# A change to a kernel

A Trainium2 kernel in Tile for eight cores. Each change is traced through the code before it is run; then its result is given, and at the end why.

## The inputs

From the reference program:

~~~python
kernel_name = 'mk_decoder_postln_d1_seqx_r4_ecc4c3'
~~~

The reference program's inputs, by name, type and shape, before any split over the cores:

~~~text
x: bfloat16 [32, 256, 256]
ctx_1024: bfloat16 [32, 120, 256]
fside_1xSxS2_0: bfloat16 [1, 256, 120]
L0_attn_Wq: bfloat16 [256, 256]
L0_attn_Wk: bfloat16 [16, 256]
L0_attn_Wv: bfloat16 [16, 256]
L0_xattn_W1: bfloat16 [256, 256]
L0_xattn_b1: bfloat16 [256]
L0_xattn_W2: bfloat16 [256, 256]
L0_xattn_b2: bfloat16 [256]
L0_ffn_Wg: bfloat16 [8, 256]
L0_ffn_W1: bfloat16 [8, 1024, 256]
L0_ffn_b1: bfloat16 [8, 1024]
L0_ffn_Wo: bfloat16 [256, 512]
L0_ffn_bo: bfloat16 [256]
~~~

## The kernel

This version passes the check below.

~~~python
import concourse.bass as bass
import concourse.tile as tile
from concourse import mybir
BF = mybir.dt.bfloat16
F32 = mybir.dt.float32
ALU = mybir.AluOpType
ACTF = mybir.ActivationFunctionType
AX = mybir.AxisListType
ALL = [list(range(8))]
GROUPS = [[0, 1], [2, 3]]
TGS = [2 * len(bs) for bs in GROUPS]
NVS = [2 * t + 7 for t in TGS]
GOF = {b: (g, 2 * i) for g, bs in enumerate(GROUPS) for i, b in enumerate(bs)}
MESH = ("core_a", "core_b", "hbm")
def input_shard_spec():
    return {
        "x": (MESH, None, None),
        "ctx_1024": (MESH, None, None),
        "L0_ffn_W1": (MESH, None, None),
        "L0_ffn_b1": (MESH, None),
    }
def kernel(tc, ins, outs):
    nc = tc.nc
    x, ctxd, fside = ins["x"], ins["ctx_1024"], ins["fside_1xSxS2_0"]
    out = outs[0]
    from contextlib import ExitStack
    with ExitStack() as es:
        cp = es.enter_context(tc.sbuf_pool(name="cp", bufs=1))
        wp = es.enter_context(tc.sbuf_pool(name="wp", bufs=2))
        sp = es.enter_context(tc.sbuf_pool(name="sp", bufs=4))
        pbig = es.enter_context(tc.psum_pool(name="pbig", bufs=2))
        po = es.enter_context(tc.psum_pool(name="po", bufs=1))
        pm = es.enter_context(tc.psum_pool(name="pm", bufs=2))
        x_n = [cp.tile([128, 2, 256], BF, name=f"x_n{b}") for b in range(4)]
        for b in range(4):
            nc.sync.dma_start(out=x_n[b][:], in_=x[b].rearrange("(t p) d -> p t d", p=128))
        wq_n = cp.tile([128, 2, 256], BF, name="wq_n")
        nc.scalar.dma_start(out=wq_n[:], in_=ins["L0_attn_Wq"].rearrange("(t p) d -> p t d", p=128))
        wkv_n = cp.tile([32, 256], BF, name="wkv_n")
        nc.scalar.dma_start(out=wkv_n[0:16, :], in_=ins["L0_attn_Wk"][:, :])
        nc.scalar.dma_start(out=wkv_n[16:32, :], in_=ins["L0_attn_Wv"][:, :])
        w1x = cp.tile([128, 2, 256], BF, name="w1x")
        nc.sync.dma_start(out=w1x[:], in_=ins["L0_xattn_W1"].rearrange("(t p) d -> p t d", p=128))
        w2x = cp.tile([128, 2, 256], BF, name="w2x")
        nc.sync.dma_start(out=w2x[:], in_=ins["L0_xattn_W2"].rearrange("(t p) d -> p t d", p=128))
        ctx_n = cp.tile([120, 4, 256], BF, name="ctx_n")
        nc.sync.dma_start(out=ctx_n[:], in_=ctxd.rearrange("b j d -> j b d"))
        fs = cp.tile([128, 2, 120], BF, name="fs")
        nc.sync.dma_start(out=fs[:], in_=fside[0].rearrange("(t p) j -> p t j", p=128))
        w1f = cp.tile([128, 8, 256], BF, name="w1f")
        nc.sync.dma_start(out=w1f[:], in_=ins["L0_ffn_W1"][0].rearrange("(k p) d -> p k d", p=128))
        wo_n = cp.tile([128, 2, 512], BF, name="wo_n")
        nc.sync.dma_start(out=wo_n[:], in_=ins["L0_ffn_Wo"].rearrange("(t p) d -> p t d", p=128))
        wg_n = cp.tile([8, 256], BF, name="wg_n")
        nc.sync.dma_start(out=wg_n[:], in_=ins["L0_ffn_Wg"][:, :])
        b1x = cp.tile([128, 2], BF, name="b1x")
        b2x = cp.tile([128, 2], BF, name="b2x")
        with nc.allow_non_contiguous_dma(reason="bias columns"):
            nc.sync.dma_start(out=b1x[:], in_=ins["L0_xattn_b1"].rearrange("(t p) -> p t", p=128))
            nc.sync.dma_start(out=b2x[:], in_=ins["L0_xattn_b2"].rearrange("(t p) -> p t", p=128))
        bo_b = cp.tile([128, 256], BF, name="bo_b")
        nc.sync.dma_start(out=bo_b[:], in_=ins["L0_ffn_bo"][:].partition_broadcast(128))
        idf = cp.tile([128, 128], F32, name="idf")
        nc.gpsimd.memset(idf[:], 0.0)
        nc.gpsimd.affine_select(out=idf[:], in_=idf[:], pattern=[[-1, 128]], compare_op=ALU.not_equal,
                                fill=1.0, base=0, channel_multiplier=1)
        ident = cp.tile([128, 128], BF, name="ident")
        nc.vector.tensor_copy(ident[:], idf[:])
        negh = cp.tile([128, 8], F32, name="negh")
        nc.gpsimd.memset(negh[:], -0.5)
        upper = cp.tile([128, 128], BF, name="upper")
        nc.gpsimd.memset(upper[:], 1.0)
        nc.gpsimd.affine_select(out=upper[:], in_=upper[:], pattern=[[1, 128]], compare_op=ALU.is_gt,
                                fill=0.0, base=0, channel_multiplier=-1)
        ones = cp.tile([128, 128], BF, name="ones")
        nc.gpsimd.memset(ones[:], 1.0)
        one8 = cp.tile([128, 8], F32, name="one8")
        nc.gpsimd.memset(one8[:], 1.0)
        iota8 = cp.tile([128, 8], F32, name="iota8")
        nc.gpsimd.iota(iota8[:], pattern=[[1, 8]], base=0, channel_multiplier=0,
                       allow_small_or_imprecise_dtypes=True)
        iotat = cp.tile([1, max(NVS)], F32, name="iotat")
        nc.gpsimd.iota(iotat[:], pattern=[[128, max(NVS)]], base=0, channel_multiplier=0,
                       allow_small_or_imprecise_dtypes=True)
        xg = [cp.tile([128, NVS[g], 256], BF, name=f"xg{g}") for g in range(2)]
        nc.gpsimd.memset(xg[1][:], 0.0)
        Xs = [nc.dram_tensor(f"Xs{g}", [NVS[g] * 128, 256], BF).ap() for g in range(2)]
        Ys = [nc.dram_tensor(f"Ys{g}", [NVS[g] * 128, 512], BF).ap() for g in range(2)]
        xg = [cp.tile([128, NVS[g], 256], BF, name=f"xg{g}") for g in range(2)]
        def T(dst, src):
            nc.tensor.transpose(dst, src, ident[0:src.shape[0], 0:src.shape[0]])
        wqT = cp.tile([128, 2, 256], BF, name="wqT")
        p = pm.tile([128, 2, 256], BF, name="p_t", tag="m")
        for kt in range(2):
            for mt in range(2):
                T(p[:, kt, mt * 128:(mt + 1) * 128], wq_n[:, mt, kt * 128:(kt + 1) * 128])
        nc.scalar.copy(wqT[:], p[:])
        wvT = cp.tile([128, 2, 16], BF, name="wvT")
        wkz = cp.tile([128, 2, 2, 4, 32], BF, name="wkz")
        nc.vector.memset(wkz[:], 0.0)
        p = pm.tile([128, 2, 32], BF, name="p_t", tag="m")
        for kt in range(2):
            T(p[:, kt, :], wkv_n[:, kt * 128:(kt + 1) * 128])
        nc.vector.tensor_copy(wvT[:], p[:, :, 16:32])
        for e in range(2):
            for kt in range(2):
                nc.vector.tensor_copy(wkz[:, kt, e, :, 16 * e:16 * e + 16],
                                      p[:, kt, 0:16].unsqueeze(1).to_broadcast([128, 4, 16]))
        xT = [cp.tile([128, 2, 256], BF, name=f"xT{b}") for b in range(4)]
        qT = [cp.tile([128, 2, 256], BF, name=f"qT{b}") for b in range(4)]
        kT = [cp.tile([128, 2, 256], BF, name=f"kT{b}") for b in range(4)]
        va = [cp.tile([128, 2, 17], BF, name=f"va{b}") for b in range(4)]
        def qkv(b):
            p = pm.tile([128, 2, 256], BF, name="p_t", tag="m")
            for kt in range(2):
                for t in range(2):
                    T(p[:, kt, t * 128:(t + 1) * 128], x_n[b][:, t, kt * 128:(kt + 1) * 128])
            nc.vector.tensor_copy(xT[b][:], p[:])
            yield
            p = pm.tile([128, 2, 256], F32, name="p_t", tag="m")
            for mt in range(2):
                for kt in range(2):
                    nc.tensor.matmul(p[:, mt, :], wqT[:, kt, mt * 128:(mt + 1) * 128], xT[b][:, kt, :],
                                     start=kt == 0, stop=kt == 1)
            nc.scalar.copy(qT[b][:], p[:])
            yield
            p = pm.tile([128, 2, 256], F32, name="p_t", tag="m")
            for e in range(2):
                for kt in range(2):
                    nc.tensor.matmul(p[:, e, :], wkz[:, kt, e].rearrange("p a b -> p (a b)"), xT[b][:, kt, :],
                                     start=kt == 0, stop=kt == 1)
            nc.vector.tensor_copy(kT[b][:], p[:])
            nc.vector.memset(va[b][:, :, 16:17], 1.0)
            yield
            p = pm.tile([128, 2, 16], F32, name="p_t", tag="m")
            for t in range(2):
                for kt in range(2):
                    nc.tensor.matmul(p[:, t, :], xT[b][:, kt, t * 128:(t + 1) * 128], wvT[:, kt, :],
                                     start=kt == 0, stop=kt == 1)
            nc.vector.tensor_copy(va[b][:, :, 0:16], p[:])
        def ln(z, outp, last=None):
            st = sp.tile([128, 2, 6], F32, name="st")
            mv = sp.tile([128, 2, 2], F32, name="mv")
            for t in range(2):
                nc.vector.bn_stats(st[:, t, :], z[:, t, :])
                nc.vector.bn_aggr(mv[:, t, :], st[:, t, :])
            rs = sp.tile([128, 2], F32, name="rs")
            ve = sp.tile([128, 2], F32, name="ve")
            nc.vector.tensor_scalar(ve[:], mv[:, :, 1], 1e-5, None, ALU.add)
            nc.gpsimd.tensor_tensor(rs[:], ve[:], negh[:, 0:2], ALU.pow)
            n = 256 if last is None else 255
            for t in range(2):
                nc.vector.tensor_scalar(outp[:, t, 0:n], z[:, t, 0:n], mv[:, t, 0:1], rs[:, t:t + 1],
                                        ALU.subtract, ALU.mult)
            if last is not None:
                for t in range(2):
                    nc.gpsimd.tensor_scalar(last[:, t:t + 1], z[:, t, 255:256], mv[:, t, 0:1], rs[:, t:t + 1],
                                            ALU.subtract, ALU.mult)
        x1 = [cp.tile([128, 2, 256], BF, name=f"x1_{b}") for b in range(4)]
        def attention(b):
            o = [po.tile([128, 16, 17], F32, name=f"o{t}", tag=f"o{t}") for t in range(2)]
            def pv(hg, Ps):
                for hh in range(4):
                    for t in range(2):
                        for kt in range(2):
                            nc.tensor.matmul(o[t][:, hg * 4 + hh, :], Ps[kt][:, hh, t * 128:(t + 1) * 128],
                                             va[b][:, kt, :], start=kt == 0, stop=kt == 1)
            prev = None
            for hg in range(4):
                mt, g0 = hg // 2, 2 * (hg % 2)
                Ps = []
                for kt in range(2):
                    s = pbig.tile([128, 4, 256], F32, name="s", tag="big")
                    for e in range(2):
                        for gi in range(2):
                            r = 32 * (g0 + gi)
                            nc.tensor.matmul(s[:, 2 * gi + e, :],
                                             kT[b][r:r + 32, e, kt * 128:(kt + 1) * 128],
                                             qT[b][r:r + 32, mt, :], start=True, stop=True)
                    P = wp.tile([128, 4, 256], BF, name="P", bufs=4)
                    nc.scalar.activation(P[:], s[:], ACTF.Exp, scale=0.25)
                    Ps.append(P)
                    yield
                if prev is not None:
                    pv(hg - 1, prev)
                prev = Ps
            yield
            pv(3, prev)
            yield
            z = wp.tile([128, 2, 256], F32, name="z1")
            for t in range(2):
                r = sp.tile([128, 16], F32, name="r16")
                nc.vector.reciprocal(r[:], o[t][:, :, 16])
                nc.vector.tensor_tensor(z[:, t, :].rearrange("p (h d) -> p h d", d=16), o[t][:, :, 0:16],
                                        r[:].unsqueeze(2).to_broadcast([128, 16, 16]), ALU.mult)
                nc.gpsimd.tensor_tensor(z[:, t, :], z[:, t, :], x_n[b][:, t, :], ALU.add)
            yield
            ln(z, x1[b])
        G = cp.tile([128, 2, 480], BF, name="G")
        mb = cp.tile([128, 4, 2, 120], F32, name="mb")
        def xprep():
            w2T = cp.tile([128, 2, 256], BF, name="w2T")
            p = pm.tile([128, 2, 256], BF, name="p_t", tag="m")
            for kt in range(2):
                for mt in range(2):
                    T(p[:, kt, mt * 128:(mt + 1) * 128], w2x[:, mt, kt * 128:(kt + 1) * 128])
            nc.vector.tensor_copy(w2T[:], p[:])
            yield
            wcT = cp.tile([128, 2, 256], BF, name="wcT")
            p = pm.tile([128, 2, 256], F32, name="p_t", tag="m")
            for it in range(2):
                for m in range(2):
                    nc.tensor.matmul(p[:, it, :], w1x[:, m, it * 128:(it + 1) * 128], w2T[:, m, :],
                                     start=m == 0, stop=m == 1)
            nc.vector.tensor_copy(wcT[:], p[:])
            yield
            wc = cp.tile([128, 2, 256], BF, name="wc")
            p = pm.tile([128, 2, 256], F32, name="p_t", tag="m")
            for ot in range(2):
                for m in range(2):
                    nc.tensor.matmul(p[:, ot, :], w2T[:, m, ot * 128:(ot + 1) * 128], w1x[:, m, :],
                                     start=m == 0, stop=m == 1)
            nc.vector.tensor_copy(wc[:], p[:])
            yield
            bc = cp.tile([128, 2], F32, name="bc")
            p = pm.tile([128, 2], F32, name="p_t", tag="m")
            for ot in range(2):
                for m in range(2):
                    nc.tensor.matmul(p[:, ot:ot + 1], w2T[:, m, ot * 128:(ot + 1) * 128], b1x[:, m:m + 1],
                                     start=m == 0, stop=m == 1)
            nc.vector.tensor_tensor(bc[:], p[:], b2x[:], ALU.add)
            bcr = cp.tile([128, 2, 128], BF, name="bcr")
            nc.vector.tensor_copy(bcr[:], bc[:].unsqueeze(2).to_broadcast([128, 2, 128]))
            yield
            ctxT = cp.tile([128, 2, 480], BF, name="ctxT")
            for kt in range(2):
                p = pm.tile([128, 480], BF, name="p_t", tag="m")
                for b in range(4):
                    T(p[:, b * 120:(b + 1) * 120], ctx_n[:, b, kt * 128:(kt + 1) * 128])
                nc.vector.tensor_copy(ctxT[:, kt, :], p[:])
            yield
            kpT = cp.tile([128, 2, 480], BF, name="kpT")
            for ot in range(2):
                p = pm.tile([128, 480], F32, name="p_t", tag="m")
                for kt in range(2):
                    nc.tensor.matmul(p[:], wcT[:, kt, ot * 128:(ot + 1) * 128], ctxT[:, kt, :],
                                     start=kt == 0, stop=kt == 1)
                nc.vector.tensor_scalar(kpT[:, ot, :], p[:], bc[:, ot:ot + 1], None, ALU.add)
            yield
            for it in range(2):
                p = pm.tile([128, 480], F32, name="p_t", tag="m")
                for ot in range(2):
                    nc.tensor.matmul(p[:], wc[:, ot, it * 128:(it + 1) * 128], kpT[:, ot, :],
                                     start=ot == 0, stop=ot == 1)
                nc.vector.tensor_scalar(G[:, it, :], p[:], 1.0 / 16, None, ALU.mult)
            yield
            p = pm.tile([128, 4, 120], F32, name="p_t", tag="m")
            for ot in range(2):
                nc.tensor.matmul(p[:].rearrange("p b j -> p (b j)"), bcr[:, ot, :], kpT[:, ot, :],
                                 start=ot == 0, stop=ot == 1)
            for t in range(2):
                nc.vector.scalar_tensor_tensor(mb[:, :, t, :], p[:], 1.0 / 16,
                                               fs[:, t, :].unsqueeze(1).to_broadcast([128, 4, 120]),
                                               ALU.mult, ALU.add)
        wall = cp.tile([128, 8, 2048], BF, name="wall")
        wgT = cp.tile([128, 2, 8], BF, name="wgT")
        woT = cp.tile([128, 4, 256], BF, name="woT")
        def fprep():
            w1c = cp.tile([128, 8, 256], BF, name="w1c")
            nc.gpsimd.tensor_tensor(w1c[:], w1f[:], w1f[:, :, 255:256].to_broadcast([128, 8, 256]), ALU.subtract)
            mine = cp.tile([128, 2, 1024], BF, name="mine")
            for kt in range(2):
                p = pm.tile([128, 8, 128], BF, name="p_t", tag="m")
                for k in range(8):
                    T(p[:, k, :], w1c[:, k, kt * 128:(kt + 1) * 128])
                nc.vector.tensor_copy(mine[:, kt, :], p[:].rearrange("p a b -> p (a b)"))
                yield
            nc.sync.dma_start(out=mine[127:128, 1, :], in_=ins["L0_ffn_b1"][:, :])
            with tc.collective(replica_groups=ALL, shared_outs=[wall[:]], sems=1) as cc:
                (recv,) = cc.sems
                inc = cc.remote_dma_broadcast_einops(wall[:], mine[:].rearrange("p a b -> p (a b)"),
                                                     remote_sem=recv, repeat="R p f -> S p R f")
                cc.wait_inc(recv, inc, acquire=[wall[:]])
            yield
            wgc = cp.tile([8, 256], BF, name="wgc")
            nc.vector.tensor_tensor(wgc[:], wg_n[:], wg_n[:, 255:256].to_broadcast([8, 256]), ALU.subtract)
            p = pm.tile([128, 2, 8], BF, name="p_t", tag="m")
            for kt in range(2):
                T(p[:, kt, :], wgc[:, kt * 128:(kt + 1) * 128])
            nc.vector.tensor_copy(wgT[:], p[:])
            yield
            p = pm.tile([128, 4, 256], BF, name="p_t", tag="m")
            for k in range(4):
                for t in range(2):
                    T(p[:, k, t * 128:(t + 1) * 128], wo_n[:, t, k * 128:(k + 1) * 128])
            nc.vector.tensor_copy(woT[:], p[:])
        def transpose_tokens(dst, src):
            p = pm.tile([128, 2, 256], BF, name="p_t", tag="m")
            for kt in range(2):
                for t in range(2):
                    T(p[:, kt, t * 128:(t + 1) * 128], src[:, t, kt * 128:(kt + 1) * 128])
            nc.vector.tensor_copy(dst[:], p[:])
        xs = [cp.tile([128, 2, 256], BF, name=f"xs{b}") for b in range(4)]
        l255 = [cp.tile([128, 2], F32, name=f"l255_{b}") for b in range(4)]
        for b in range(4):
            nc.gpsimd.memset(xs[b][:, :, 255:256], 1.0)
        def xattn(b):
            x1T = wp.tile([128, 2, 256], BF, name="x1T")
            transpose_tokens(x1T, x1[b])
            p = pm.tile([128, 2, 120], F32, name="p_t", tag="m")
            for t in range(2):
                for kt in range(2):
                    nc.tensor.matmul(p[:, t, :], x1T[:, kt, t * 128:(t + 1) * 128],
                                     G[:, kt, b * 120:(b + 1) * 120], start=kt == 0, stop=kt == 1)
            yield
            s2 = wp.tile([128, 2, 120], F32, name="s2")
            nc.vector.tensor_tensor(s2[:], p[:], mb[:, b], ALU.add)
            nm = sp.tile([128, 2], F32, name="nm")
            nc.vector.tensor_reduce(nm[:], s2[:], axis=AX.X, op=ALU.max, negate=True)
            P2 = wp.tile([128, 2, 120], BF, name="P2")
            sm = sp.tile([128, 2], F32, name="sm")
            for t in range(2):
                nc.scalar.activation(P2[:, t, :], s2[:, t, :], ACTF.Exp, bias=nm[:, t:t + 1],
                                     accum_out=sm[:, t:t + 1])
            yield
            rm = sp.tile([128, 2], F32, name="rm")
            nc.vector.reciprocal(rm[:], sm[:])
            pt = pm.tile([120, 2, 128], BF, name="p_t", tag="m")
            for t in range(2):
                T(pt[:, t, :], P2[:, t, :])
            P2T = wp.tile([120, 2, 128], BF, name="P2T")
            nc.vector.tensor_copy(P2T[:], pt[:])
            yield
            p = pm.tile([128, 2, 256], F32, name="p_t", tag="m")
            for t in range(2):
                nc.tensor.matmul(p[:, t, :], P2T[:, t, :], ctx_n[:, b, :], start=True, stop=True)
            yield
            z = wp.tile([128, 2, 256], F32, name="z2")
            for t in range(2):
                nc.vector.scalar_tensor_tensor(z[:, t, :], p[:, t, :], rm[:, t:t + 1], x1[b][:, t, :],
                                               ALU.mult, ALU.add)
            xsT = wp.tile([128, 2, 256], BF, name="xsT")
            ln(z, xs[b], last=l255[b])
            yield
            transpose_tokens(xsT, xs[b])
            yield
            gate(b, xsT)
        x2b = [cp.tile([128, 2, 256], F32, name=f"x2b{b}") for b in range(4)]
        m8 = [cp.tile([128, TGS[g], 8], F32, name=f"m8_{g}") for g in range(2)]
        mi = [cp.tile([128, TGS[g], 8], mybir.dt.uint32, name=f"mi{g}") for g in range(2)]
        wts = [cp.tile([128, TGS[g], 2], F32, name=f"wts{g}") for g in range(2)]
        posi = [cp.tile([128, 2, TGS[g]], mybir.dt.uint32, name=f"posi{g}") for g in range(2)]
        emap = [cp.tile([1, NVS[g]], mybir.dt.int32, name=f"emap{g}") for g in range(2)]
        def gate(b, xsT):
            g, t0 = GOF[b]
            p = pm.tile([128, 2, 8], F32, name="p_t", tag="m")
            for t in range(2):
                for kt in range(2):
                    nc.tensor.matmul(p[:, t, :], xsT[:, kt, t * 128:(t + 1) * 128], wgT[:, kt, :],
                                     start=kt == 0, stop=kt == 1)
            lg = sp.tile([128, 2, 8], F32, name="lg")
            nc.vector.tensor_copy(lg[:], p[:])
            for t in range(2):
                nc.vector.max(m8[g][:, t0 + t, :], lg[:, t, :])
                nc.vector.max_index(mi[g][:, t0 + t, :], m8[g][:, t0 + t, :], lg[:, t, :])
        def route(g):
            TG, NV = TGS[g], NVS[g]
            fi = sp.tile([128, 2, TG], F32, name="fi")
            nc.vector.tensor_copy(fi[:], mi[g][:, :, 0:2].rearrange("p t k -> p k t"))
            oh = wp.tile([128, 2 * TG, 8], BF, name="oh")
            nc.vector.tensor_tensor(oh[:], iota8[:].unsqueeze(1).to_broadcast([128, 2 * TG, 8]),
                                    fi[:].rearrange("p k t -> p (k t)").unsqueeze(2).to_broadcast([128, 2 * TG, 8]),
                                    ALU.is_equal)
            ohs = wp.tile([128, TG, 8], BF, name="ohs")
            nc.vector.tensor_tensor(ohs[:], oh[:, 0:TG, :], oh[:, TG:2 * TG, :], ALU.add)
            p = pm.tile([128, TG + 1, 8], F32, name="p_t", tag="m")
            nc.tensor.matmul(p[:, 0:TG, :].rearrange("p a b -> p (a b)"), upper[:],
                             ohs[:].rearrange("p a b -> p (a b)"),
                             start=True, stop=False, skip_group_check=True)
            for t in range(TG):
                nc.tensor.matmul(p[:, t + 1:, :], ones[:], ohs[:, t:t + 1, :].to_broadcast([128, TG - t, 8]),
                                 start=False, stop=t == TG - 1, skip_group_check=True)
            c0 = sp.tile([128, 8], F32, name="c0")
            nc.vector.tensor_scalar(c0[:], p[:, TG, :], 63.5, 1073741824.0, ALU.add, ALU.add)
            cnt = sp.tile([128, 8], F32, name="cnt")
            nc.vector.tensor_scalar(cnt[:], c0[:], -1073741824.0, None, ALU.add)
            inc = sp.tile([128, 8], F32, name="inc")
            nc.vector.tensor_tensor_scan(inc[:], one8[:], cnt[:], 0.0, ALU.mult, ALU.add)
            base = sp.tile([128, 8], F32, name="base")
            nc.vector.tensor_tensor(base[:], inc[:], cnt[:], ALU.subtract)
            slot = sp.tile([128, TG, 8], F32, name="slot")
            nc.vector.tensor_tensor(slot[:], p[:, 0:TG, :], base[:].unsqueeze(1).to_broadcast([128, TG, 8]), ALU.add)
            pr = sp.tile([128, 2, TG, 8], F32, name="pr")
            nc.vector.tensor_tensor(pr[:], oh[:].rearrange("p (k t) e -> p k t e", k=2),
                                    slot[:].unsqueeze(1).to_broadcast([128, 2, TG, 8]), ALU.mult)
            pf = sp.tile([128, 2, TG], F32, name="pf")
            nc.vector.tensor_reduce(pf[:], pr[:], axis=AX.X, op=ALU.add)
            nc.vector.tensor_copy(posi[g][:], pf[:])
            ge = sp.tile([1, NV, 8], F32, name="ge", bufs=2)
            nc.vector.tensor_tensor(ge[:], iotat[:, 0:NV].unsqueeze(2).to_broadcast([1, NV, 8]),
                                    inc[0:1, :].unsqueeze(1).to_broadcast([1, NV, 8]), ALU.is_ge)
            ef = sp.tile([1, NV], F32, name="ef")
            nc.vector.tensor_reduce(ef[:], ge[:], axis=AX.X, op=ALU.add)
            nc.vector.tensor_scalar(emap[g][:], ef[:], 7.0, 2048.0, ALU.min, ALU.mult)
        def weights(g):
            TG = TGS[g]
            d = sp.tile([128, TG, 8], F32, name="d8")
            nc.vector.tensor_tensor(d[:], m8[g][:], m8[g][:, :, 0:1].to_broadcast([128, TG, 8]), ALU.subtract)
            eg = sp.tile([128, TG, 8], F32, name="eg")
            nc.scalar.activation(eg[:], d[:], ACTF.Exp)
            zs = sp.tile([128, TG], F32, name="zs")
            nc.vector.tensor_reduce(zs[:], eg[:], axis=AX.X, op=ALU.add)
            us = sp.tile([128, TG], F32, name="us")
            nc.vector.tensor_tensor(us[:], eg[:, :, 0], eg[:, :, 1], ALU.add)
            dn = sp.tile([128, TG], F32, name="dn")
            nc.vector.scalar_tensor_tensor(dn[:], zs[:], 1e-9, us[:], ALU.mult, ALU.add)
            rd = sp.tile([128, TG], F32, name="rd")
            nc.vector.reciprocal(rd[:], dn[:])
            nc.vector.scalar_tensor_tensor(wts[g][:], eg[:, :, 0:2], 0.5, rd[:].unsqueeze(2).to_broadcast([128, TG, 2]),
                                           ALU.mult, ALU.mult)
            sc = sp.tile([128, TG], F32, name="sc")
            nc.vector.tensor_tensor(sc[:], us[:], rd[:], ALU.mult)
            for bb, b in enumerate(GROUPS[g]):
                for t in range(2):
                    q = sc[:, 2 * bb + t:2 * bb + t + 1]
                    nc.vector.scalar_tensor_tensor(x2b[b][:, t, 0:255], bo_b[:, 0:255], q, xs[b][:, t, 0:255],
                                                   ALU.mult, ALU.add)
                    nc.vector.scalar_tensor_tensor(x2b[b][:, t, 255:256], bo_b[:, 255:256], q, l255[b][:, t:t + 1],
                                                   ALU.mult, ALU.add)
        def dispatch(g):
            TG, NV = TGS[g], NVS[g]
            scat = []
            for tt in range(TG):
                for k in range(2):
                    d = nc.gpsimd.indirect_dma_start(
                        out=Xs[g][:, :],
                        out_offset=bass.IndirectOffsetOnAxis(ap=posi[g][:, k, tt:tt + 1], axis=0),
                        in_=xs[GROUPS[g][tt // 2]][:, tt % 2, :], in_offset=None,
                        bounds_check=NV * 128 - 1, oob_is_err=False)
                    for o in scat:
                        tc.declare_no_dep(d.ins, o, reason="slots of two pairs differ")
                    scat.append(d.ins)
            cuts = [0, NV // 4, NV // 2, NV]
            for c0, c1 in zip(cuts, cuts[1:]):
                ld = nc.sync.dma_start(out=xg[g][:, c0:c1, :],
                                       in_=Xs[g].rearrange("(v p) d -> p v d", p=128)[:, c0:c1, :])
                for o in scat:
                    tc.add_manual_dep(ld.ins, o.name,
                                      mybir.DependencyInfo(mybir.DependencyClass.Sync, mybir.DependencyReason.DATA),
                                      reason="all scatters land first")
        wflat = wall[:].rearrange("p e f -> p (e f)")
        def expert(g, v):
            p = pm.tile([128, 2, 128], BF, name="p_t", tag="m")
            for kt in range(2):
                T(p[:, kt, :], xg[g][:, v, kt * 128:(kt + 1) * 128])
            xgT = wp.tile([128, 2, 128], BF, name="xgT")
            nc.scalar.copy(xgT[:], p[:])
            h = pbig.tile([128, 2, 512], F32, name="h", tag="big")
            off = nc.values_load(emap[g][0:1, v:v + 1], engines=[mybir.EngineType.PE],
                                 min_val=0, max_val=7 * 2048,
                                 skip_runtime_bounds_check_because="the map is clamped to the last expert")
            for c in (1, 0):
                for kt in range(2):
                    w0 = kt * 1024 + c * 512
                    nc.tensor.matmul(h[:, c, :], xgT[:, kt, :],
                                     wflat[:, w0:w0 + 7 * 2048 + 512][:, bass.ds(off, 512)],
                                     start=kt == 0, stop=kt == 1)
            th = wp.tile([128, 512], BF, name="th")
            nc.scalar.activation(th[:], h[:, 1, :], ACTF.Tanh, scale=0.5)
            u = wp.tile([128, 512], BF, name="u", bufs=4)
            nc.vector.scalar_tensor_tensor(u[:], th[:], 1.0, h[:, 0, :], ALU.add, ALU.mult)
            nc.sync.dma_start(out=Ys[g][v * 128:(v + 1) * 128, :], in_=u[:])
        res = [cp.tile([128, 2, 256], BF, name=f"res{b}") for b in range(4)]
        every = [cp.tile([128, 8, 512], BF, name=f"every{b}") for b in range(4)]
        def combine(b):
            g, t0 = GOF[b]
            z = wp.tile([128, 2, 256], F32, name="z3")
            for t in range(2):
                tt = t0 + t
                gt = pbig.tile([128, 4, 128], F32, name="gt", tag="big")
                for k in range(2):
                    c = wp.tile([128, 512], BF, name="cg", bufs=4)
                    nc.gpsimd.indirect_dma_start(
                        out=c[:], out_offset=None, in_=Ys[g][:, :],
                        in_offset=bass.IndirectOffsetOnAxis(ap=posi[g][:, k, tt:tt + 1], axis=0),
                        bounds_check=NVS[g] * 128 - 1, oob_is_err=False)
                    dg = wp.tile([128, 128], BF, name="dg")
                    nc.vector.tensor_scalar(dg[:], ident[:], wts[g][:, tt, k:k + 1], None, ALU.mult)
                    for m in range(4):
                        nc.tensor.matmul(gt[:, m, :], c[:, m * 128:(m + 1) * 128], dg[:],
                                         start=(k == 0 and m == 0), stop=k == 1, skip_group_check=True)
                gts = wp.tile([128, 4, 128], BF, name="gts")
                nc.scalar.copy(gts[:], gt[:])
                p = pm.tile([128, 256], F32, name="p_t", tag="m")
                for k in range(4):
                    nc.tensor.matmul(p[:], gts[:, k, :], woT[:, k, :], start=k == 0, stop=k == 3)
                nc.vector.tensor_tensor(z[:, t, :], p[:], x2b[b][:, t, :], ALU.add)
            ln(z, res[b])
            with tc.collective(replica_groups=ALL, shared_outs=[every[b][:]], sems=1) as cc:
                (recv,) = cc.sems
                inc = cc.remote_dma_broadcast_einops(every[b][:], res[b][:].rearrange("p a b -> p (a b)"),
                                                     remote_sem=recv, repeat="R p f -> S p R f")
                cc.wait_inc(recv, inc, acquire=[every[b][:]])
            for t in range(2):
                nc.sync.dma_start(
                    out=out.rearrange("(r b) (t p) d -> b t p r d", b=4, p=128)[b, t],
                    in_=every[b][:, :, t * 256:(t + 1) * 256])
        def steps(gen):
            for _ in gen:
                yield
        def run(gen):
            for _ in gen:
                pass
        def chain(*gens):
            for gen in gens:
                yield from gen
        def each(fn, *args):
            for a in args:
                fn(*a)
                yield
        def weave(main, side, ratio):
            acc = 0.0
            for _ in main:
                acc += ratio
                while acc >= 1:
                    acc -= 1
                    next(side, None)
            run(side)
        run(qkv(0))
        for g in range(2):
            nc.vector.memset(xg[g][:], 0.0)
            nc.sync.dma_start(out=Xs[g].rearrange("(p v) d -> p (v d)", p=128),
                              in_=xg[g][:].rearrange("p v d -> p (v d)"))
        weave(attention(0), chain(fprep(), qkv(1), xprep()), 1.5)
        weave(attention(1), chain(xattn(0), qkv(2)), 1)
        weave(attention(2), chain(xattn(1), each(route, (0,)), each(dispatch, (0,)), qkv(3)), 1)
        weights(0)
        weave(attention(3), chain(xattn(2), each(expert, *[(0, v) for v in range(4)])), 1)
        weave(xattn(3), each(expert, *[(0, v) for v in range(4, 8)]), 0.7)
        route(1)
        dispatch(1)
        for v in range(8, NVS[0]):
            expert(0, v)
        weights(1)
        for b in range(2):
            combine(b)
        for v in range(NVS[1]):
            expert(1, v)
        for b in range(2, 4):
            combine(b)
~~~

## The check

Each version is built for the chip and then run in the instruction-level simulator with its race detector on. The run must end, and the outputs must be finite and agree with the reference within bounds. A version can fail by a data race, a semaphore race, a deadlock, NaN or inf, wrong values, a read of memory that it has not written, or a refusal by the build. The simulator fills memory that was never written with NaN and refuses most reads of bytes that still belong to an earlier tile. Tile gives a tile its slot at its first write; tiles of one tag take their slots in the order in which the code first writes them, while other ready work may be reordered; a deadlock over slots is found when the kernel is built.

## Change 1, to the kernel above

~~~diff
--- before.py
+++ after.py
@@ -28,7 +28,7 @@
         cp = es.enter_context(tc.sbuf_pool(name="cp", bufs=1))
         wp = es.enter_context(tc.sbuf_pool(name="wp", bufs=2))
         sp = es.enter_context(tc.sbuf_pool(name="sp", bufs=4))
-        pbig = es.enter_context(tc.psum_pool(name="pbig", bufs=2))
+        ps = es.enter_context(tc.psum_pool(name="ps", bufs=4))
         po = es.enter_context(tc.psum_pool(name="po", bufs=1))
         pm = es.enter_context(tc.psum_pool(name="pm", bufs=2))
         x_n = [cp.tile([128, 2, 256], BF, name=f"x_n{b}") for b in range(4)]
@@ -60,14 +60,18 @@
             nc.sync.dma_start(out=b2x[:], in_=ins["L0_xattn_b2"].rearrange("(t p) -> p t", p=128))
         bo_b = cp.tile([128, 256], BF, name="bo_b")
         nc.sync.dma_start(out=bo_b[:], in_=ins["L0_ffn_bo"][:].partition_broadcast(128))
-        idf = cp.tile([128, 128], F32, name="idf")
-        nc.gpsimd.memset(idf[:], 0.0)
-        nc.gpsimd.affine_select(out=idf[:], in_=idf[:], pattern=[[-1, 128]], compare_op=ALU.not_equal,
+        ident = cp.tile([128, 128], BF, name="ident")
+        nc.gpsimd.memset(ident[:], 0.0)
+        nc.gpsimd.affine_select(out=ident[:], in_=ident[:], pattern=[[-1, 128]], compare_op=ALU.not_equal,
                                 fill=1.0, base=0, channel_multiplier=1)
-        ident = cp.tile([128, 128], BF, name="ident")
-        nc.vector.tensor_copy(ident[:], idf[:])
         negh = cp.tile([128, 8], F32, name="negh")
         nc.gpsimd.memset(negh[:], -0.5)
+        mask = cp.tile([128, 8], F32, name="mask")
+        nc.gpsimd.memset(mask[:], 1.0)
+        nc.gpsimd.affine_select(out=mask[:], in_=mask[:], pattern=[[-16, 8]], compare_op=ALU.is_ge,
+                                fill=0.0, base=0, channel_multiplier=1)
+        nc.gpsimd.affine_select(out=mask[:], in_=mask[:], pattern=[[16, 8]], compare_op=ALU.is_ge,
+                                fill=0.0, base=15, channel_multiplier=-1)
         upper = cp.tile([128, 128], BF, name="upper")
         nc.gpsimd.memset(upper[:], 1.0)
         nc.gpsimd.affine_select(out=upper[:], in_=upper[:], pattern=[[1, 128]], compare_op=ALU.is_gt,
@@ -84,9 +88,18 @@
                        allow_small_or_imprecise_dtypes=True)
         xg = [cp.tile([128, NVS[g], 256], BF, name=f"xg{g}") for g in range(2)]
         nc.gpsimd.memset(xg[1][:], 0.0)
-        Xs = [nc.dram_tensor(f"Xs{g}", [NVS[g] * 128, 256], BF).ap() for g in range(2)]
-        Ys = [nc.dram_tensor(f"Ys{g}", [NVS[g] * 128, 512], BF).ap() for g in range(2)]
-        xg = [cp.tile([128, NVS[g], 256], BF, name=f"xg{g}") for g in range(2)]
+        Xs = [nc.dram_tensor(f"Xs{g}", [NVS[g] * 128, 258], BF).ap() for g in range(2)]
+        Cs = [nc.dram_tensor(f"Cs{g}", [TGS[g] * 256, 512], BF).ap() for g in range(2)]
+        xg = [cp.tile([128, NVS[g], 258], BF, name=f"xg{g}") for g in range(2)]
+        I32 = mybir.dt.int32
+        nc.vector.memset(xg[0][:], 0.0)
+        nc.gpsimd.memset(xg[0][:].bitcast(I32)[:, :, 128:129], 1 << 20)
+        xs = [[cp.tile([128, 2, 258], BF, name=f"xs{b}_{k}") for k in range(2)] for b in range(4)]
+        for b in range(4):
+            for k in range(2):
+                nc.gpsimd.memset(xs[b][k][:, :, 255:256], 1.0)
+                nc.gpsimd.iota(xs[b][k][:].bitcast(I32)[:, :, 128:129], pattern=[[256, 2]],
+                               base=256 * GOF[b][1] + k, channel_multiplier=2)
         def T(dst, src):
             nc.tensor.transpose(dst, src, ident[0:src.shape[0], 0:src.shape[0]])
         wqT = cp.tile([128, 2, 256], BF, name="wqT")
@@ -96,19 +109,16 @@
                 T(p[:, kt, mt * 128:(mt + 1) * 128], wq_n[:, mt, kt * 128:(kt + 1) * 128])
         nc.scalar.copy(wqT[:], p[:])
         wvT = cp.tile([128, 2, 16], BF, name="wvT")
-        wkz = cp.tile([128, 2, 2, 4, 32], BF, name="wkz")
-        nc.vector.memset(wkz[:], 0.0)
+        wkr = cp.tile([128, 2, 8, 16], BF, name="wkr")
         p = pm.tile([128, 2, 32], BF, name="p_t", tag="m")
         for kt in range(2):
             T(p[:, kt, :], wkv_n[:, kt * 128:(kt + 1) * 128])
+        for kt in range(2):
+            nc.vector.tensor_copy(wkr[:, kt], p[:, kt, 0:16].unsqueeze(1).to_broadcast([128, 8, 16]))
         nc.vector.tensor_copy(wvT[:], p[:, :, 16:32])
-        for e in range(2):
-            for kt in range(2):
-                nc.vector.tensor_copy(wkz[:, kt, e, :, 16 * e:16 * e + 16],
-                                      p[:, kt, 0:16].unsqueeze(1).to_broadcast([128, 4, 16]))
         xT = [cp.tile([128, 2, 256], BF, name=f"xT{b}") for b in range(4)]
         qT = [cp.tile([128, 2, 256], BF, name=f"qT{b}") for b in range(4)]
-        kT = [cp.tile([128, 2, 256], BF, name=f"kT{b}") for b in range(4)]
+        kT = [wp.tile([128, 8, 256], BF, name="kT", bufs=3) for b in range(4)]
         va = [cp.tile([128, 2, 17], BF, name=f"va{b}") for b in range(4)]
         def qkv(b):
             p = pm.tile([128, 2, 256], BF, name="p_t", tag="m")
@@ -124,13 +134,19 @@
                                      start=kt == 0, stop=kt == 1)
             nc.scalar.copy(qT[b][:], p[:])
             yield
-            p = pm.tile([128, 2, 256], F32, name="p_t", tag="m")
-            for e in range(2):
-                for kt in range(2):
-                    nc.tensor.matmul(p[:, e, :], wkz[:, kt, e].rearrange("p a b -> p (a b)"), xT[b][:, kt, :],
-                                     start=kt == 0, stop=kt == 1)
-            nc.vector.tensor_copy(kT[b][:], p[:])
-            nc.vector.memset(va[b][:, :, 16:17], 1.0)
+            p = pm.tile([128, 256], F32, name="p_t", tag="m")
+            for kt in range(2):
+                nc.tensor.matmul(p[:], wkr[:, kt].rearrange("p a b -> p (a b)"), xT[b][:, kt, :],
+                                 start=kt == 0, stop=kt == 1)
+            kr = wp.tile([128, 256], BF, name="kr")
+            nc.vector.tensor_copy(kr[:], p[:])
+            if b == 0:
+                for j in range(8):
+                    nc.vector.tensor_scalar(kT[b][:, j, :], kr[:], mask[:, j:j + 1], None, ALU.mult)
+            else:
+                nc.gpsimd.tensor_tensor(kT[b][:], kr[:].unsqueeze(1).to_broadcast([128, 8, 256]),
+                                        mask[:].unsqueeze(2).to_broadcast([128, 8, 256]), ALU.mult)
+            nc.gpsimd.memset(va[b][:, :, 16:17], 1.0)
             yield
             p = pm.tile([128, 2, 16], F32, name="p_t", tag="m")
             for t in range(2):
@@ -159,33 +175,26 @@
         x1 = [cp.tile([128, 2, 256], BF, name=f"x1_{b}") for b in range(4)]
         def attention(b):
             o = [po.tile([128, 16, 17], F32, name=f"o{t}", tag=f"o{t}") for t in range(2)]
-            def pv(hg, Ps):
-                for hh in range(4):
+            def pv(j, Ps):
+                for mt in range(2):
                     for t in range(2):
                         for kt in range(2):
-                            nc.tensor.matmul(o[t][:, hg * 4 + hh, :], Ps[kt][:, hh, t * 128:(t + 1) * 128],
+                            nc.tensor.matmul(o[t][:, mt * 8 + j, :], Ps[kt][:, mt, t * 128:(t + 1) * 128],
                                              va[b][:, kt, :], start=kt == 0, stop=kt == 1)
             prev = None
-            for hg in range(4):
-                mt, g0 = hg // 2, 2 * (hg % 2)
+            for j in range(8):
                 Ps = []
                 for kt in range(2):
-                    s = pbig.tile([128, 4, 256], F32, name="s", tag="big")
-                    for e in range(2):
-                        for gi in range(2):
-                            r = 32 * (g0 + gi)
-                            nc.tensor.matmul(s[:, 2 * gi + e, :],
-                                             kT[b][r:r + 32, e, kt * 128:(kt + 1) * 128],
-                                             qT[b][r:r + 32, mt, :], start=True, stop=True)
-                    P = wp.tile([128, 4, 256], BF, name="P", bufs=4)
+                    s = ps.tile([128, 2, 256], F32, name="s", tag="s")
+                    nc.tensor.matmul(s[:], kT[b][:, j, kt * 128:(kt + 1) * 128], qT[b][:], start=True, stop=True)
+                    P = wp.tile([128, 2, 256], BF, name="P", bufs=6)
                     nc.scalar.activation(P[:], s[:], ACTF.Exp, scale=0.25)
                     Ps.append(P)
+                    if kt == 1 and prev is not None:
+                        pv(j - 1, prev)
                     yield
-                if prev is not None:
-                    pv(hg - 1, prev)
                 prev = Ps
-            yield
-            pv(3, prev)
+            pv(7, prev)
             yield
             z = wp.tile([128, 2, 256], F32, name="z1")
             for t in range(2):
@@ -281,9 +290,9 @@
                 inc = cc.remote_dma_broadcast_einops(wall[:], mine[:].rearrange("p a b -> p (a b)"),
                                                      remote_sem=recv, repeat="R p f -> S p R f")
                 cc.wait_inc(recv, inc, acquire=[wall[:]])
-            yield
+        def gprep():
             wgc = cp.tile([8, 256], BF, name="wgc")
-            nc.vector.tensor_tensor(wgc[:], wg_n[:], wg_n[:, 255:256].to_broadcast([8, 256]), ALU.subtract)
+            nc.gpsimd.tensor_tensor(wgc[:], wg_n[:], wg_n[:, 255:256].to_broadcast([8, 256]), ALU.subtract)
             p = pm.tile([128, 2, 8], BF, name="p_t", tag="m")
             for kt in range(2):
                 T(p[:, kt, :], wgc[:, kt * 128:(kt + 1) * 128])
@@ -300,10 +309,7 @@
                 for t in range(2):
                     T(p[:, kt, t * 128:(t + 1) * 128], src[:, t, kt * 128:(kt + 1) * 128])
             nc.vector.tensor_copy(dst[:], p[:])
-        xs = [cp.tile([128, 2, 256], BF, name=f"xs{b}") for b in range(4)]
         l255 = [cp.tile([128, 2], F32, name=f"l255_{b}") for b in range(4)]
-        for b in range(4):
-            nc.gpsimd.memset(xs[b][:, :, 255:256], 1.0)
         def xattn(b):
             x1T = wp.tile([128, 2, 256], BF, name="x1T")
             transpose_tokens(x1T, x1[b])
@@ -340,9 +346,10 @@
                 nc.vector.scalar_tensor_tensor(z[:, t, :], p[:, t, :], rm[:, t:t + 1], x1[b][:, t, :],
                                                ALU.mult, ALU.add)
             xsT = wp.tile([128, 2, 256], BF, name="xsT")
-            ln(z, xs[b], last=l255[b])
-            yield
-            transpose_tokens(xsT, xs[b])
+            ln(z, xs[b][0], last=l255[b])
+            nc.vector.tensor_copy(xs[b][1][:, :, 0:255], xs[b][0][:, :, 0:255])
+            yield
+            transpose_tokens(xsT, xs[b][0])
             yield
             gate(b, xsT)
         x2b = [cp.tile([128, 2, 256], F32, name=f"x2b{b}") for b in range(4)]
@@ -423,7 +430,7 @@
             for bb, b in enumerate(GROUPS[g]):
                 for t in range(2):
                     q = sc[:, 2 * bb + t:2 * bb + t + 1]
-                    nc.vector.scalar_tensor_tensor(x2b[b][:, t, 0:255], bo_b[:, 0:255], q, xs[b][:, t, 0:255],
+                    nc.vector.scalar_tensor_tensor(x2b[b][:, t, 0:255], bo_b[:, 0:255], q, xs[b][0][:, t, 0:255],
                                                    ALU.mult, ALU.add)
                     nc.vector.scalar_tensor_tensor(x2b[b][:, t, 255:256], bo_b[:, 255:256], q, l255[b][:, t:t + 1],
                                                    ALU.mult, ALU.add)
@@ -435,7 +442,7 @@
                     d = nc.gpsimd.indirect_dma_start(
                         out=Xs[g][:, :],
                         out_offset=bass.IndirectOffsetOnAxis(ap=posi[g][:, k, tt:tt + 1], axis=0),
-                        in_=xs[GROUPS[g][tt // 2]][:, tt % 2, :], in_offset=None,
+                        in_=xs[GROUPS[g][tt // 2]][k][:, tt % 2, :], in_offset=None,
                         bounds_check=NV * 128 - 1, oob_is_err=False)
                     for o in scat:
                         tc.declare_no_dep(d.ins, o, reason="slots of two pairs differ")
@@ -455,39 +462,47 @@
                 T(p[:, kt, :], xg[g][:, v, kt * 128:(kt + 1) * 128])
             xgT = wp.tile([128, 2, 128], BF, name="xgT")
             nc.scalar.copy(xgT[:], p[:])
-            h = pbig.tile([128, 2, 512], F32, name="h", tag="big")
+            h = [ps.tile([128, 512], F32, name=f"h{c}", tag="s") for c in range(2)]
             off = nc.values_load(emap[g][0:1, v:v + 1], engines=[mybir.EngineType.PE],
                                  min_val=0, max_val=7 * 2048,
                                  skip_runtime_bounds_check_because="the map is clamped to the last expert")
             for c in (1, 0):
                 for kt in range(2):
                     w0 = kt * 1024 + c * 512
-                    nc.tensor.matmul(h[:, c, :], xgT[:, kt, :],
+                    nc.tensor.matmul(h[c][:], xgT[:, kt, :],
                                      wflat[:, w0:w0 + 7 * 2048 + 512][:, bass.ds(off, 512)],
                                      start=kt == 0, stop=kt == 1)
             th = wp.tile([128, 512], BF, name="th")
-            nc.scalar.activation(th[:], h[:, 1, :], ACTF.Tanh, scale=0.5)
+            nc.scalar.activation(th[:], h[1][:], ACTF.Tanh, scale=0.5)
             u = wp.tile([128, 512], BF, name="u", bufs=4)
-            nc.vector.scalar_tensor_tensor(u[:], th[:], 1.0, h[:, 0, :], ALU.add, ALU.mult)
-            nc.sync.dma_start(out=Ys[g][v * 128:(v + 1) * 128, :], in_=u[:])
+            nc.vector.scalar_tensor_tensor(u[:], th[:], 1.0, h[0][:], ALU.add, ALU.mult)
+            d = nc.gpsimd.indirect_dma_start(
+                out=Cs[g][:, :],
+                out_offset=bass.IndirectOffsetOnAxis(ap=xg[g][:].bitcast(I32)[:, v, 128:129], axis=0),
+                in_=u[:], in_offset=None, bounds_check=TGS[g] * 256 - 1, oob_is_err=False)
+            for o in cscat[g]:
+                tc.declare_no_dep(d.ins, o, reason="every pair has a row of its own")
+            cscat[g].append(d.ins)
+        cscat = [[], []]
         res = [cp.tile([128, 2, 256], BF, name=f"res{b}") for b in range(4)]
-        every = [cp.tile([128, 8, 512], BF, name=f"every{b}") for b in range(4)]
+        every = [wp.tile([128, 8, 512], BF, name="every", bufs=2) for b in range(4)]
         def combine(b):
             g, t0 = GOF[b]
             z = wp.tile([128, 2, 256], F32, name="z3")
             for t in range(2):
                 tt = t0 + t
-                gt = pbig.tile([128, 4, 128], F32, name="gt", tag="big")
+                c = wp.tile([128, 2, 512], BF, name="cg", bufs=3)
+                ld = nc.sync.dma_start(out=c[:], in_=Cs[g].rearrange("(t p k) d -> t p k d", p=128, k=2)[tt])
+                for o in cscat[g]:
+                    tc.add_manual_dep(ld.ins, o.name,
+                                      mybir.DependencyInfo(mybir.DependencyClass.Sync, mybir.DependencyReason.DATA),
+                                      reason="all rows land first")
+                gt = ps.tile([128, 4, 128], F32, name="gt", tag="s")
                 for k in range(2):
-                    c = wp.tile([128, 512], BF, name="cg", bufs=4)
-                    nc.gpsimd.indirect_dma_start(
-                        out=c[:], out_offset=None, in_=Ys[g][:, :],
-                        in_offset=bass.IndirectOffsetOnAxis(ap=posi[g][:, k, tt:tt + 1], axis=0),
-                        bounds_check=NVS[g] * 128 - 1, oob_is_err=False)
-                    dg = wp.tile([128, 128], BF, name="dg")
+                    dg = wp.tile([128, 128], BF, name="dg", bufs=4)
                     nc.vector.tensor_scalar(dg[:], ident[:], wts[g][:, tt, k:k + 1], None, ALU.mult)
                     for m in range(4):
-                        nc.tensor.matmul(gt[:, m, :], c[:, m * 128:(m + 1) * 128], dg[:],
+                        nc.tensor.matmul(gt[:, m, :], c[:, k, m * 128:(m + 1) * 128], dg[:],
                                          start=(k == 0 and m == 0), stop=k == 1, skip_group_check=True)
                 gts = wp.tile([128, 4, 128], BF, name="gts")
                 nc.scalar.copy(gts[:], gt[:])
@@ -528,14 +543,13 @@
             run(side)
         run(qkv(0))
         for g in range(2):
-            nc.vector.memset(xg[g][:], 0.0)
             nc.sync.dma_start(out=Xs[g].rearrange("(p v) d -> p (v d)", p=128),
-                              in_=xg[g][:].rearrange("p v d -> p (v d)"))
-        weave(attention(0), chain(fprep(), qkv(1), xprep()), 1.5)
-        weave(attention(1), chain(xattn(0), qkv(2)), 1)
-        weave(attention(2), chain(xattn(1), each(route, (0,)), each(dispatch, (0,)), qkv(3)), 1)
+                              in_=xg[0][:, 0:NVS[g], :].rearrange("p v d -> p (v d)"))
+        weave(attention(0), chain(qkv(1), xprep(), gprep()), 0.7)
+        weave(attention(1), chain(xattn(0), qkv(2), fprep()), 0.8)
+        weave(attention(2), chain(qkv(3), xattn(1), each(route, (0,)), each(dispatch, (0,))), 0.8)
         weights(0)
-        weave(attention(3), chain(xattn(2), each(expert, *[(0, v) for v in range(4)])), 1)
+        weave(attention(3), chain(xattn(2), each(expert, *[(0, v) for v in range(4)])), 0.6)
         weave(xattn(3), each(expert, *[(0, v) for v in range(4, 8)]), 0.7)
         route(1)
         dispatch(1)
~~~

### Trace

1. Hunks in order.
   - Pool `pbig` (2 slots) becomes `ps` with 4 slots, tag "s".
   - `ident` is built directly in bf16, `idf` goes, and `mask` [128,8] is new.
   - `Xs` and `xg` rows grow to 258. `Ys` becomes `Cs` [TGS*256, 512]. `xs` becomes two tiles per batch carrying an int32 row number.
   - `wkz` becomes `wkr`; `kT` moves to `wp` with 3 slots.
   - `qkv` builds `kr`, then eight masked copies.
   - `attention` loops over 8 `j`, with `P` in 6 slots.
   - `fprep` is split into `fprep` and `gprep`.
   - `xattn`, `weights` and `dispatch` take `xs[b][k]`.
   - `expert` uses two `h` tiles and scatters into `Cs`; `combine` loads `Cs`. `every` moves to `wp` with 2 slots.
   - The prefill and the weave order change.

2. PSUM. `ps`: `s` is 2*256*4 = 2048 bytes, `h[c]` 512*4 = 2048, `gt` 2048, so 4 slots are 4 banks. `po` has o0 and o1 at 16*17*4 = 1088 bytes, 2 banks. `pm` has 2 banks, its largest tile being 8*128*2 = 2048. The total is 8 banks, so it fits.

3. SBUF growth per partition.
   - Smaller: `idf` -512, `wkz`/`wkr` -512, `P` 8192 to 6144, `every` 32768 to 16384.
   - Larger: `mask` +32, `xg` +120, `xs` 4096 to 8256, `kT` 4096 to 12288, `kr` +1024, `cg` 4096 to 6144, `dg` +512.
   - The sum is about -3.4 KB. Space falls.

4. Mask values. The first select keeps 1 where p-16j >= 0, the second where 15-p+16j >= 0. For j=0 rows 0..15 remain, for j=3 rows 48..63, for j=7 rows 112..127. `ident` keeps zero where p-i != 0 holds and is filled with 1 on the diagonal; bf16 holds both exactly.

5. Are the heads still right? `wkr[:, kt]` repeats the 16 key columns 8 times, so `kr` row p is key dim p%16, and `kT[b][:, j, :]` keeps only block j. With `qT[b][:]` as moving operand [128, 2, 256] (512 columns), the product for mt contracts only rows 16j..16j+15 of q tile mt, which is head 8*mt+j. `pv` writes `o[t][:, mt * 8 + j, :]`, the same head. The output of one matmul is exactly one bank.

6. Accumulation bits. In `pv` the `kt` loop is innermost, so each start/stop pair on `o[t]` is adjacent. The Trainium skill's PSUM page says a first matmul clears bits over the bank, not data. Finished heads keep their values and no pair is cut by another's start. In `gt`, only k=0, m=0 starts; the other m columns then find cleared bits and overwrite, and k=1 adds.

7. Slots of `P`. At j, two are live plus the two of j-1. At j=3 the fourth pair takes the slots of j=0, and `pv(0)` was issued at j=1. At j=7 it takes those of j=4, read by `pv(4)` at j=5. After the loop `pv(7, prev)` uses the last pair, since `prev = Ps` ran at j=7. Tag "s" is freed by each activation, so there is no cycle there.

8. `kT` has 3 slots for 4 tiles. First writes come in order qkv(0), qkv(1), qkv(2), qkv(3). `kT[3]` needs `kT[0]` released; its last reader is in attention(0), and qkv(3) is woven with attention(2), all of whose predecessors are issued. The wait is satisfiable. For b>0 the GpSimd product reads `kr` and `mask`, both SBUF, so no PSUM operand reaches that engine.

9. Weave order against definitions. xattn(0) needs `G`, `mb`, `wgT`: xprep and gprep sit in the first chain, drained by `run(side)`. `gprep` retains a yield between `wgT` and `woT`, so it is a generator. `fprep` fills `wall` beside attention(1); the first expert is beside attention(3). route(0) follows xattn(0) and xattn(1). Each producer precedes its consumer.

10. Row numbers. Viewed as int32 the 258 columns give 129, and index 128 is bf16 columns 256..257, clear of the 1.0 at 255. Row stride is 516 bytes, a multiple of 4. The value is 256*(t0+t) + 2p + k: smallest 0, for b=1, t=1, p=127, k=1 it is 512+256+254+1 = 1023. `Cs` has 4*256 = 1024 rows. The load `"(t p k) d -> t p k d"` reads row 256*tt+2p+k, the same formula. Does k=1 carry the token? `tensor_copy(xs[b][1][:, :, 0:255], ...)` fills it, and the memset sets column 255.

11. Pads. `xg[0]` is zeroed, then its index column is set to 1<<20; the two writes overlap, and Tile orders tracked accesses. Both `Xs` are prefilled from `xg[0][:, 0:NVS[g], :]`, with NVS = 15 in both groups. A pad row therefore carries 1048576, above the bound 1023, and `oob_is_err=False` drops it. DMA here does not cast, so the bits survive.

12. Is every row of `Cs` written before it is read? Eight blocks of pairs plus at most 7 partial ones make 15, and expert(0, v) runs for 0..3, 4..7, 8..14 before combine(0); expert(1, v) runs for 0..14 before combine(2). So all 1024 rows are written. `cscat` is bound before the first call of `expert`, though it stands below its definition.

13. Order on `Cs`. Scatters are freed from each other by `declare_no_dep`, and their in-bounds rows are distinct by step 10. The load gets a Sync dependency on each entry of `cscat[g]`, 15 of them. The DMA page of the Trainium skill says only the completion semaphore orders dependent DMAs, and this edge asks for that. `u` has 4 slots, each held until its scatter ends.

14. `xg[1]` of the second list is no longer memset. Its only readers are expert(1), and dispatch(1) loads cuts 0..3, 3..7, 7..15, covering all 15 blocks. The older `xg[1]` memset only occupies the shared tag before that. The load into `xg[0]` must follow both prefill reads, a tracked write after read.

15. `h` order: c=1 is written first, then c=0, two of four slots. `h[1]` frees after the tanh, `h[0]` after `u`. Neither waits on a later tile.

16. `every` with 2 slots: `every[2]` reuses the slot of `every[0]`. Could a peer write while this core's output DMAs still read? The tile is named in `shared_outs`, and the collective has ready signals that its peers wait for; the local release needs both output DMAs of combine(0). The program is the same on all cores, so the slots agree. Where the ready signal is placed relative to that release lies inside the builder, not in the printed lines; this remains the weakest closure.

17. Operands: the `dg` scalar and `mask` scalar are fp32 [128,1] in SBUF; `wgc` on GpSimd reads SBUF only; `wkr` is read from PSUM by VectorE. All are legal.

18. Weighing. No certain fault was met. The riskiest new accesses are the reused `every` slot, closed by `shared_outs=[every[b][:]]`, and the read of `Cs`, closed by the loop of `add_manual_dep` over `cscat[g]`. The forecast is that the version should pass, with a race over `every` as the main remaining doubt.

Verdict before the run: it passes the check (chance of passing: 80 in 100).

### Result

The version passed the check.

## Why change 1 passed

A near version read memory that it had not written, or went out of bounds:

~~~text
concourse.bass_interp.WorkerFailure: Worker process crashed during simulation: 1 (exit code 1), 2 (exit code 1), 3 (exit code 1), 4 (exit code 1), 5 (exit code 1), 6 (exit code 1), 7 (exit code 1), 8 (exit code 1)
Worker 1 raised RuntimeError: Attempt to read data for sbuf tensor wgT_236 (id: 67) accessed memory that's uninitialized
(The other workers' errors are in this exception's `raised`, and on stderr.)
~~~

From that version to this one:

~~~diff
--- before.py
+++ after.py
@@ -291,7 +291,7 @@
                                                      remote_sem=recv, repeat="R p f -> S p R f")
                 cc.wait_inc(recv, inc, acquire=[wall[:]])
-            yield
+        def gprep():
             wgc = cp.tile([8, 256], BF, name="wgc")
-            nc.vector.tensor_tensor(wgc[:], wg_n[:], wg_n[:, 255:256].to_broadcast([8, 256]), ALU.subtract)
+            nc.gpsimd.tensor_tensor(wgc[:], wg_n[:], wg_n[:, 255:256].to_broadcast([8, 256]), ALU.subtract)
             p = pm.tile([128, 2, 8], BF, name="p_t", tag="m")
             for kt in range(2):
@@ -546,5 +546,5 @@
             nc.sync.dma_start(out=Xs[g].rearrange("(p v) d -> p (v d)", p=128),
                               in_=xg[0][:, 0:NVS[g], :].rearrange("p v d -> p (v d)"))
-        weave(attention(0), chain(qkv(1), xprep()), 0.7)
+        weave(attention(0), chain(qkv(1), xprep(), gprep()), 0.7)
         weave(attention(1), chain(xattn(0), qkv(2), fprep()), 0.8)
         weave(attention(2), chain(qkv(3), xattn(1), each(route, (0,)), each(dispatch, (0,))), 0.8)
~~~

The easiest place to break is the new program order around `wgT`. `gate(b, xsT)` at the end of `xattn(0)` multiplies by `wgT[:, kt, :]`. Tile makes a read wait for a write only if that write was traced earlier, and `chain` runs its generators strictly one after another (from the code).

In the near version the write `nc.vector.tensor_copy(wgT[:], p[:])` stood behind a `yield` in `fprep`. Its second weave was already `chain(xattn(0), qkv(2), fprep())`, so all of `xattn(0)`, its gate included, was traced before `fprep` started. The gate's matmul had no earlier writer to wait for. The message agrees: a read of `wgT_236` "accessed memory that's uninitialized". It does not print the reader, but the matmul in `gate` is the only reader of `wgT` in the code.

Here `def gprep():` cuts that part out, and `chain(qkv(1), xprep(), gprep())` puts it in the first weave. `weave` ends with `run(side)`, so `wgT` and `woT` are written before `xattn(0)` begins. Moving the `wgc` subtraction to `nc.gpsimd` plays no part in the fault.

The rest of `fprep`, which fills `wall`, may stay late: its first reader is `expert(0, 0)`, in the weave of `attention(3)`.

The trace in hindsight. Step 9 decided it: "xattn(0) needs `G`, `mb`, `wgT`: xprep and gprep sit in the first chain, drained by `run(side)`" names what the near version lacked: `xprep` stood in its first chain too, but the write of `wgT` did not. The recounts hold: 8 PSUM banks, an SBUF change of -3368 bytes before padding, last row 512+256+254+1 = 1023, and 8+7 = 15 blocks. Step 16 left open where the builder places the ready signal for the reused `every` slot, a guess about unprinted lines. The pass shows that the detector reported no race there; it settles nothing about a chip.

To carry over. When a setup generator is moved later in a woven order, list every tile it writes and find each one's first reader in traced order; split off the part whose reader comes earlier, as `wgT` was split from `wall` here.
